# A change to a kernel

A Trainium2 kernel in raw Bass. Each change is traced through the code before it is run; then its result is given, and at the end why.

## The kernel

This version passes the check below. Parts that the changes do not touch are left out, as marked.

~~~python
from contextlib import ExitStack, contextmanager
import numpy as np
import concourse.bass as bass
from concourse import mybir
SUBLAYERS = range(0, 12)
ALU = mybir.AluOpType
ACT = mybir.ActivationFunctionType
AX = mybir.AxisListType
F32 = mybir.dt.float32
BF16 = mybir.dt.bfloat16
U8 = mybir.dt.uint8
P = 128
BATCH, SEQ, DIM = 8, 64, 256
TOK = BATCH * SEQ
TILES = TOK // P
KD = DIM // P
HEADS, HD = 16, 128
CTX, CDIM = 1601, 128
QT = HEADS * SEQ // P
# ... lines 20 to 22 left out
def unique(name):
    SERIAL[0] += 1
    return f"{name}_{SERIAL[0]}"
# ... lines 26 to 33 left out
def stage(nc, *names):
    with ExitStack() as ctx:
        sems = {n: ctx.enter_context(nc.semaphore(unique(n))) for n in names}
        with nc.Block() as block:
            yield block, sems
        release_cleared()
        for s in sems.values():
            nc.sync.sem_clear(s)
        release_later(ctx)
@contextmanager
def fetch(nc, *pairs):
    with ExitStack() as ctx:
        arrived = ctx.enter_context(nc.semaphore(unique("arrived")))
        for dst, src in pairs:
            nc.sync.dma_start(dst, src).then_inc(arrived, 16)
        def fetched(engine):
            engine.wait_ge(arrived, 16 * len(pairs))
        yield fetched
        nc.sync.sem_clear(arrived)
        release_later(ctx)
# ... lines 54 to 57 left out
        self.engine, self.semaphore, self.count = engine, semaphore, 0
# ... lines 59 to 67 left out
def layernorm(nc, M, residual_in=None):
    with ExitStack() as ctx:
        stats = ctx.enter_context(nc.sbuf_tensor(unique("ln_stats"), [P, TILES, 6], F32))
        mv = ctx.enter_context(nc.sbuf_tensor(unique("ln_mv"), [P, TILES, 2], F32))
        rstd = ctx.enter_context(nc.sbuf_tensor(unique("ln_rstd"), [P, TILES], F32))
        var = ctx.enter_context(nc.sbuf_tensor(unique("ln_var"), [P, 2, TILES], F32))
        with stage(nc, "ln_step", "ln_var", "ln_root", "ln_ready", "ln_turned") as (block, S):
            @block.vector
            def _(dve):
# ... lines 77 to 85 left out
                step(nc.vector.reciprocal(rstd[:, :], rstd[:, :]))
                refine(nc, step, rstd[:, :], var[:, 0, :], var[:, 1, :])
                for t in range(TILES):
                    nc.vector.tensor_scalar(M.XN[:, t, :], M.X[:, t, :], mv[:, t, 0:1], rstd[:, t:t + 1],
                                            ALU.subtract, ALU.mult).then_inc(S["ln_ready"], 1)
            @block.tensor
            def _(pe):
                for t in range(TILES):
                    pe.wait_ge(S["ln_ready"], t + 1)
                    for k in range(KD):
                        last = nc.tensor.transpose(M.bank[k][:, t * P:(t + 1) * P],
                                                   M.XN[:, t, k * P:(k + 1) * P], M.ident[:, :])
                last.then_inc(S["ln_turned"], 1)
            @block.scalar
            def _(act):
                act.wait_ge(S["ln_var"], 1)
                nc.scalar.sqrt(rstd[:, :], var[:, 0, :]).then_inc(S["ln_root"], 1)
# ... lines 103 to 193 stand in the diff
    N = HG * SEQ
    main = CTX - 16 if dca else CTX
    tiles = [(lo, min(main, lo + P)) for lo in range(0, main, P)]
    NT = len(tiles)
    SPAN = U * NT
    NG = U * BATCH
    NI = NG * NT
    SUB, EXP, VAL = NT + 3, NT + 4, NT + 5
    RING, BANKS, KEYS = 20, 3, 3 if norm else 2
    V_BANKS, M_BANKS = ((3, 7), (5, 6)) if kind == "mask" else ((3,), (5,))
    T_BANK, X_BANK = 4, 6
    HALF = 2 * BANK
    LEAD = {"mask": 0, "rms": SPAN + 4, "dca": SPAN}[kind]
    BY_ACT = (2, 5, 8, 11) if norm else range(NT)
    PAIRS = [range(a, min(a + 2, NT)) for a in range(0, NT, 2)]
    with ExitStack() as ctx:
        def sb(name, shape, dt=F32):
            return ctx.enter_context(nc.sbuf_tensor(unique(name), shape, dt))
# ... lines 212 to 214 left out
        if not dca:
            rows = sb("ctx_rows", [P, 2, NT, CDIM])
        if kind == "mask":
            hidden8, hidden = sb("hidden8", [P, BATCH, NT], U8), sb("hidden", [P, BATCH, NT])
        if norm:
            wk, ksq = sb("wk_sb", [P, HEADS * HD]), sb("ksq", [P, 2, HALF])
            rk, var, aid = (sb(n, [P, 3, NT, HEADS]) for n in ("rk", "key_var", "key_aid"))
        if dca:
            wkv, brow, gain, pair = M.wkv, M.krow, M.key_gain, M.pair
# ... lines 224 to 227 left out
        SLOTS = 3 if norm else 1
        with stage(nc, "first_in", "keys_in0", "keys_in1", "keys_in2", "rows_in0", "rows_in1", "ready", "scored", "by_act",
# ... lines 230 to 265 left out
            def _(sp):
                if kind == "mask":
                    sp.dma_start(hidden8[:, :, :], A["mask_rows"]).then_inc(S["first_in"], 16)
                if norm:
                    sp.dma_start(wk[:, :], W["Wk"]).then_inc(S["first_in"], 16)
                for s in range(BATCH):
                    if s >= KEYS:
                        if dca:
                            sp.wait_ge(S["projected"], NT * (s - KEYS + 1))
# ... lines 275 to 282 left out
            def _(pe):
                def project_half(v, s, t, half, lo, hi, bank):
# ... lines 285 to 288 left out
                    if v >= 2:
                        pe.wait_ge(S["squared"], v - 1 if v <= LEAD else v)
# ... lines 291 to 294 left out
                    last.then_inc(S["projected"], 1)
                def project_keys(s, t):
# ... lines 297 to 304 left out
                    nc.tensor.matmul(M.bank[X_BANK + t % 2][0:hi - lo, :], ctxT[:, s % KEYS, lo:hi], wkv[:, :],
                                     start=True, stop=True).then_inc(S["projected"], 1)
# ... lines 307 to 318 left out
                for i in STEPS:
                    if i == 0 and norm:
                        pe.wait_ge(S["squared"], LEAD)
# ... lines 322 to 380 left out
                    if g is not None:
                        pe.wait_ge(S["summed"], NT * (g + 1))
# ... lines 383 to 401 left out
            def _(act):
                def square_half(v, s, t, half, lo, hi, bank):
                    act.wait_ge(S["projected"], v + 1)
# ... lines 405 to 432 left out
                for i in STEPS:
# ... lines 434 to 443 left out
                    if 0 <= i - EXP < NI:
# ... lines 445 to 447 left out
                        bias = hidden[0:m, s, t:t + 1] if kind == "mask" else 0.0
                        nc.scalar.activation(x, x, ACT.Exp, bias=bias, scale=scale).then_inc(S["exped"], 1)
                    s = key_stats(i, 3 if dca else 1)
                    if s is not None:
                        act.wait_ge(S["var_ready"], s + 1)
                        nc.scalar.sqrt(rk[:, s % SLOTS, :, :], var[:, s % SLOTS, :, :]).then_inc(S["root_ready"], 1)
                    if 0 <= i < NI and i % NT in BY_ACT:
                        g, s, t, lo, hi, m = at(i)
                        act.wait_ge(S["scored"], i + 1)
                        if i >= RING:
                            act.wait_ge(S["valued"], i - RING + 1)
                            act.wait_ge(S["summed"], i - RING + 1)
                        if norm:
                            act.wait_ge(S["scaled"], s + 1)
                            for h in range(HG):
                                q, k = slice(h * SEQ, (h + 1) * SEQ), HG * (g % U) + h
                                last = nc.scalar.activation(probs[0:m, i % RING, q], M.bank[i % BANKS][0:m, q], ACT.Identity,
                                                            scale=rk[0:m, s % SLOTS, t, k:k + 1])
                            last.then_inc(S["by_act"], 1)
                        else:
                            nc.scalar.copy(probs[0:m, i % RING, :], M.bank[i % BANKS][0:m, :]).then_inc(S["by_act"], 1)
# ... lines 469 to 477 left out
            def _(dve):
                step = Chain(dve, S["step"])
                def reduce_half(v, s, t, half, lo, hi, bank):
                    dve.wait_ge(S["squared"], v + 1)
# ... lines 482 to 484 left out
                def bias_keys(s, t):
                    m = tiles[t][1] - tiles[t][0]
                    dve.wait_ge(S["projected"], NT * s + t + 1)
# ... lines 488 to 491 left out
                def reduce_keys(s, t):
                    m, n = tiles[t][1] - tiles[t][0], NT * s + t
                    dve.wait_ge(S["squared"], n + 1)
                    nc.vector.tensor_reduce(var[0:m, 0, t, :], ksq[0:m, n % 2, :].rearrange("p (h d) -> p h d", d=16),
                                            AX.X, ALU.add).then_inc(S["reduced"], 1)
                def mean_square(s):
                    y, width, eps = var[:, s % SLOTS, :, :], (HD if norm else 16), (1e-5 if norm else 1e-6)
                    dve.wait_ge(S["reduced"], (SPAN if norm else NT) * (s + 1))
                    nc.vector.tensor_scalar(y, y, 1.0 / width, eps, ALU.mult, ALU.add).then_inc(S["var_ready"], 1)
                def inverse_root(s):
                    y, v, x = (z[:, s % SLOTS, :, :] for z in (rk, var, aid))
                    dve.wait_ge(S["root_ready"], s + 1)
# ... lines 504 to 507 left out
                    nc.vector.tensor_tensor(y, y, x, ALU.mult).then_inc(S["scaled"], 1)
# ... lines 509 to 515 left out
                for i in STEPS:
# ... lines 517 to 523 left out
                    if 0 <= i < NI:
                        g, s, t, lo, hi, m = at(i)
                        x, bank, kept = top[0:m, g % 2, :], M.bank[i % BANKS][0:m, :], probs[0:m, i % RING, :]
                        if t not in BY_ACT:
                            dve.wait_ge(S["scored"], i + 1)
                            if i >= RING:
                                dve.wait_ge(S["valued"], i - RING + 1)
                                dve.wait_ge(S["summed"], i - RING + 1)
                            dve.wait_ge(S["scaled"], s + 1)
# ... lines 533 to 569 left out
                    if g is not None:
                        z = rest[:, g % 2, :]
                        dve.wait_ge(S["sum_turned"], g + 1)
                        nc.vector.tensor_reduce(z, turned, AX.X, ALU.add).then_inc(S["sum_ready"], 1)
                        if kind == "mask":
                            dve.wait_ge(S["sum_ready"], g + 1)
                            nc.vector.tensor_scalar(z, z, 1e-30, None, ALU.max).then_inc(S["sum_clamped"], 1)
                            dve.wait_ge(S["sum_clamped"], g + 1)
                        else:
                            dve.wait_ge(S["sum_ready"], g + 1)
# ... lines 580 to 584 left out
                        else:
                            nc.vector.reciprocal(z, z).then_inc(S["rest_ready"], 1)
# ... lines 587 to 600 left out
            def _(pool):
                def scale_keys(s, n):
                    pool.wait_ge(S["scaled"], s + 1)
# ... lines 604 to 608 left out
                for i in STEPS:
                    if 0 <= i - VAL < NI:
# ... lines 611 to 614 left out
                        if t == 0:
                            if g >= 2:
                                pool.wait_ge(S["sum_turned"], g - 1)
                            nc.gpsimd.tensor_copy(a, x).then_inc(S["summed"], 1)
                        else:
                            pool.wait_ge(S["summed"], j)
                            nc.gpsimd.tensor_tensor(a, a, x, ALU.add).then_inc(S["summed"], 1)
                    if key_pair(i, NT + 4):
                        scale_keys(*key_pair(i, NT + 4))
def heads_out(nc, M, wv, wo, kv_heads, fetched):
    with ExitStack() as ctx:
        def sb(name, shape, dt=F32):
            return ctx.enter_context(nc.sbuf_tensor(unique(name), shape, dt))
        oT = sb("oT", [P, 2, TOK])
        with stage(nc, "o_ready", "o_copied", "o_used", "sum_ready") as (block, S):
            @block.tensor
            def _(pe):
                fetched(pe)
                for h in range(HEADS + 1):
                    if h < HEADS:
                        if h >= 2:
                            pe.wait_ge(S["o_copied"], h - 1)
                        v = h * kv_heads // HEADS
                        nc.tensor.matmul(M.bank[h % 2], wv[:, v * HD:(v + 1) * HD], M.QT[:, :, h, :],
# ... lines 639 to 644 left out
                        last.then_inc(S["o_used"], 1)
            @block.scalar
            def _(act):
                for h in range(HEADS):
                    act.wait_ge(S["o_ready"], h + 1)
                    if h >= 2:
                        act.wait_ge(S["o_used"], h - 1)
                    nc.scalar.copy(oT[:, h % 2, :], M.bank[h % 2]).then_inc(S["o_copied"], 1)
            @block.vector
            def _(dve):
                dve.wait_ge(S["o_used"], HEADS)
                for t in range(TILES):
                    nc.vector.tensor_tensor(M.X[:, t, :], M.X[:, t, :], M.bank[2 + t][:, 0:DIM], ALU.add)
def cross_attention(nc, M, A, layer, kind):
    W = {n[len(layer) + 1:]: a for n, a in A.items() if n.startswith(layer + "_")}
# ... lines 660 to 666 stand in the diff
            context_columns(nc, M, A, kind, HD ** -0.5, W)
            heads_out(nc, M, wv, wo, kv_heads, fetched)
def products(nc, M, loads, items, fetched=None):
    NB = 4
    rank = []
    seen = {"act": 0, "dve": 0}
    for _, _, engine, _ in items:
        seen[engine] += 1
        rank.append(seen[engine])
    with stage(nc, "loaded", "product", "act_out", "dve_out", "act_step", "dve_step") as (block, S):
        out = {"act": S["act_out"], "dve": S["dve_out"]}
        @block.sync
        def _(sp):
            for dst, src in loads:
                sp.dma_start(dst, src).then_inc(S["loaded"], 16)
        @block.tensor
        def _(pe):
            if loads:
                pe.wait_ge(S["loaded"], 16 * len(loads))
            if fetched:
                fetched(pe)
            for n, (pairs, cols, engine, _) in enumerate(items):
                if n >= NB:
                    pe.wait_ge(out[items[n - NB][2]], rank[n - NB])
                for i, (lhsT, rhs) in enumerate(pairs):
                    rows = lhsT.shape[-1] if len(lhsT.shape) == 2 else P
# ... lines 693 to 695 left out
        def take(engine, me, step):
            if loads:
                engine.wait_ge(S["loaded"], 16 * len(loads))
            if fetched:
                fetched(engine)
# ... lines 701 to 707 left out
        def _(act):
            take(act, "act", Chain(act, S["act_step"]))
        @block.vector
        def _(dve):
            take(dve, "dve", Chain(dve, S["dve_step"]))
# ... lines 713 to 716 left out
def turn(nc, M, src, dst, width, bf=None):
    chunks = (width + P - 1) // P
    psum = M.bank if bf is None else M.bank16
    ident = M.ident if bf is None else M.ident16
    with stage(nc, "turned", "copied") as (block, S):
        @block.tensor
        def _(pe):
            for c in range(chunks):
                m = min(P, width - c * P)
                if c >= 4:
                    pe.wait_ge(S["copied"], c - 3)
                for t in range(TILES):
                    last = nc.tensor.transpose(psum[c % 4][0:m, t * P:(t + 1) * P],
                                               src[:, t, c * P:c * P + m], ident[:, :])
                last.then_inc(S["turned"], 1)
        @block.scalar
        def _(act):
            for c in range(chunks):
                m = min(P, width - c * P)
                act.wait_ge(S["turned"], c + 1)
                nc.scalar.copy(dst[0:m, c, :], psum[c % 4][0:m, 0:TOK]).then_inc(S["copied"], 1)
def spread_row(nc, dst, src, n):
    return dst, src.rearrange("(o d) -> o d", o=1).broadcast_to([P, n])
def rmsnorm(nc, M, src, dst, gain, width, eps):
    G = TILES * DIM // width
    with nc.sbuf_tensor(unique("square"), [P, TILES, DIM], F32) as sq, \
            nc.sbuf_tensor(unique("mean_square"), [P, 3, G], F32) as sums, \
# ... lines 744 to 746 left out
        ms, root, scratch = (sums[:, i, :] for i in range(3))
        @block.vector
        def _(dve):
# ... lines 750 to 752 left out
            nc.vector.tensor_scalar(ms, ms, 1.0 / width, eps, ALU.mult, ALU.add).then_inc(S["ms_ready"], 1)
            dve.wait_ge(S["root_ready"], 1)
# ... lines 755 to 762 left out
        def _(act):
            act.wait_ge(S["ms_ready"], 1)
            nc.scalar.sqrt(root, ms).then_inc(S["root_ready"], 1)
def silu(nc, x, scratch):
    with stage(nc, "tanh_ready", "step") as (block, S):
        @block.scalar
        def _(act):
            nc.scalar.activation(scratch, x, ACT.Tanh, scale=0.5).then_inc(S["tanh_ready"], 1)
        @block.vector
        def _(dve):
            step = Chain(dve, S["step"])
            dve.wait_ge(S["tanh_ready"], 1)
            step(nc.vector.tensor_scalar(scratch, scratch, 0.5, 0.5, ALU.mult, ALU.add))
            nc.vector.tensor_tensor(x, x, scratch, ALU.mult)
# ... lines 777 to 789 left out
def block_queries(nc, M, A, src, heads, dh):
    per = P // dh
    with nc.sbuf_tensor(unique("block_mask"), [P, per], F32) as mask:
        with stage(nc, "loaded") as (block, S):
            @block.sync
            def _(sp):
                sp.dma_start(mask[:, :], A[f"c_block{dh}"]).then_inc(S["loaded"], 16)
            @block.vector
            def _(dve):
                dve.wait_ge(S["loaded"], 16)
                for h in range(heads):
                    nc.vector.tensor_scalar(M.QT[:, h, :], src[:, h // per, :], mask[:, h % per:h % per + 1], None, ALU.mult)
def local_attention(nc, M, A, heads, dh, keys, values, keep, bias, decay, scale):
    units = [(t, g) for t in range(TILES) for g in range(heads // 4)]
    wide = dh == HD
    with ExitStack() as ctx:
        def sb(name, shape, dt=F32):
            return ctx.enter_context(nc.sbuf_tensor(unique(name), shape, dt))
# ... lines 808 to 813 left out
        with stage(nc, "loaded", "step", "s_ready", "s_read", "max_ready", "exp_ready", "p_ready", "turned",
                   "pT_ready", "o_ready", "o_copied") as (block, S):
            loads = [(table[:, 1, :], A[bias])] if bias else []
# ... lines 817 to 821 left out
            def _(sp):
                for dst, src in loads:
                    sp.dma_start(dst, src).then_inc(S["loaded"], 16)
# ... lines 825 to 865 left out
            def _(act):
                for u in range(len(units) + 2):
                    if u < len(units) and not decay:
                        act.wait_ge(S["max_ready"], u + 1)
                        for j in range(4):
                            nc.scalar.activation(s[:, u % 2, j, :], s[:, u % 2, j, :], ACT.Exp, bias=mx[:, u % 2, j:j + 1],
                                                 scale=scale, accum_out=tot[:, u % 2, j:j + 1]).then_inc(S["exp_ready"], 1)
# ... lines 873 to 935 left out
def wide_attention(nc, M, A, layer, kv, wq_src, wk_src, wv_src, wo_src, rotary, replace, rows=None, then=None):
    GROUPS, UNITS = 4, 16
    KV = kv // GROUPS
    scale = HD ** -0.5
    with ExitStack() as ctx:
        def sb(name, shape, dt=F32):
            return ctx.enter_context(nc.sbuf_tensor(unique(name), shape, dt))
        wq, wo = sb("w_q", [P, GROUPS, KD, 4 * HD]), sb("w_o", [P, HEADS, DIM])
        wk, wv = sb("w_k", [P, GROUPS, KD, KV * HD]), sb("w_v", [P, GROUPS, KD, KV * HD])
        QT, KT, V = sb("QT", [P, 2, 4, TOK]), sb("KT", [P, 2, KV, TOK]), sb("V", [P, 2, TILES, KV * HD])
# ... lines 946 to 990 left out
        with stage(nc, "projected", "act_took", "dve_took", "rotated", "s_ready", "s_read", "max_ready", "exp_ready", "p_ready",
                   "turned", "pT_ready", "o_ready", "o_copied", "out_ready", "added", "wo_in", "step") as (block, S):
            @block.sync
            def _(sp):
                load_group(1)
                sp.dma_start(wo[:, :, :], wo_src).then_inc(S["wo_in"], 16)
                for g in range(2, GROUPS):
                    load_group(g)
                if then:
                    then()
                sp.wait_ge(S["wo_in"], 16)
# ... lines 1002 to 1004 left out
            def _(pe):
                def project(x):
# ... lines 1007 to 1099 left out
            def _(act):
                def take(x):
# ... lines 1102 to 1109 left out
                    else:
# ... lines 1111 to 1113 left out
                        if rows:
                            last = nc.scalar.activation(dst, M.bank[c % 2], ACT.Identity,
                                                        bias=qk_bias[:, "qk".index(what), h:h + 1], scale=1.0)
# ... lines 1117 to 1119 left out
                def expose(u):
                    act.wait_ge(S["max_ready"], u + 1)
                    for j in range(4):
                        last = nc.scalar.activation(s[:, u % 2, j, :], s[:, u % 2, j, :], ACT.Exp, bias=mx[:, u % 2, j:j + 1],
                                                    scale=scale, accum_out=tot[:, u % 2, j:j + 1])
# ... lines 1125 to 1225 left out
def attention_L0(nc, M, A, then=None):
# ... lines 1227 to 1234 left out
def attention_L1(nc, M, A):
    H, D = 16, 16
    with ExitStack() as ctx:
        def sb(name, shape):
            return ctx.enter_context(nc.sbuf_tensor(unique(name), shape, F32))
# ... lines 1240 to 1247 left out
        fetched = ctx.enter_context(fetch(nc, (w[:, :, :], chunked(A["L1_attn_w_qkvT"])),
# ... lines 1249 to 1277 left out
            def _(act):
                act.wait_ge(S["diff"], 1)
                nc.scalar.activation(heads, heads, ACT.Exp, scale=D ** -0.5).then_inc(S["exped"], 1)
            @block.sync
            def _(sp):
                for t in range(TILES):
                    sp.wait_ge(S["o_ready"], t + 1)
                    for half in range(2):
                        sp.dma_start(A["scratch"][2 * t + half].rearrange("h n d -> n h d"),
                                     O[half * SEQ:(half + 1) * SEQ, t, :, :]).then_inc(S["scattered"], 16)
                sp.wait_ge(S["scattered"], 16 * BATCH)
                sp.dma_start(Y[:, :, :], A["scratch"].rearrange("b h n d -> (b h n d)").rearrange(
                    "(t p c) -> p t c", p=P, c=DIM)).then_inc(S["gathered"], 16)
                sp.wait_ge(S["gathered"], 16)
# ... lines 1292 to 1295 left out
    W = {n[8:]: a for n, a in A.items() if n.startswith("L2_attn_")}
    with ExitStack() as ctx:
        def sb(name, shape):
            return ctx.enter_context(nc.sbuf_tensor(unique(name), shape, F32))
        gain = sb("gain", [P, 2, DIM])
# ... lines 1301 to 1306 left out
        loads = [(w[:, :, i, :], chunked(W[n])) for i, n in enumerate(("Wq", "Wk", "Wv", "Wg"))]
# ... lines 1308 to 1311 left out
        fetched = ctx.enter_context(fetch(nc, *loads))
# ... lines 1313 to 1319 left out
            def _(dve):
                fetched_gains(dve)
# ... lines 1322 to 1324 left out
        M.O, M.V = sb("O", [P, TILES, DIM]), sb("V", [P, TILES, DIM])
# ... lines 1326 to 1352 left out
                def _(pe):
                    for t in range(TILES):
                        for c in range(KD):
                            last = nc.tensor.transpose(M.bank[t // 2][:, (t % 2) * DIM + c * P:(t % 2) * DIM + (c + 1) * P],
                                                       vT[:, c, t * P:(t + 1) * P], M.ident[:, :])
                    last.then_inc(S["turned"], 1)
                @block.scalar
                def _(act):
                    act.wait_ge(S["turned"], 1)
                    nc.scalar.copy(M.V[:, :, :].rearrange("p t d -> p (t d)"),
                                   M.psum[:, 0:2, :].rearrange("p a b -> p (a b)"))
# ... lines 1364 to 1368 left out
            def _(dve):
                nc.vector.tensor_tensor(xr[:, :, :], xr[:, :, :], gate[:, :, :], ALU.mult)
# ... lines 1371 to 1398 left out
def last_rows(nc, M, QN, ctxl, wkv, rowp, gain, heads8, four, own, vbias):
    with ExitStack() as ctx:
        def sb(name, shape):
            return ctx.enter_context(nc.sbuf_tensor(unique(name), shape, F32))
        kd, sq, st = sb("last_keys", [P, DIM]), sb("last_squares", [P, DIM]), sb("last_stat", [P, 3, HEADS])
# ... lines 1404 to 1406 left out
        with stage(nc, "repeated", "keys_out", "vals_out", "step", "var_ready", "root_ready", "keys_ready", "keys_turned", "keysT_ready",
# ... lines 1408 to 1442 left out
            def _(act):
# ... lines 1444 to 1446 left out
                nc.scalar.activation(kT[:, :, :].rearrange("p c k -> p (c k)"), M.bank[5][:, 0:KD * P], ACT.Identity,
                                     bias=gain[:, 1:2], scale=gain[:, 0:1]).then_inc(S["keysT_ready"], 1)
# ... lines 1449 to 1500 left out
def cross_attention_L2(nc, M, A):
    D = 16
    W = {n[9:]: a for n, a in A.items() if n.startswith("L2_xattn_")}
    with ExitStack() as ctx:
        def sb(name, shape, where=ctx):
            return where.enter_context(nc.sbuf_tensor(unique(name), shape, F32))
        M.QT = sb("QT", [P, BATCH, HEADS, SEQ])
        M.OT = M.XNT
        M.wkv, M.krow = sb("wkv", [P, 2 * DIM]), sb("krow", [P, DIM])
        M.key_gain, M.pair = sb("key_gain", [P, 2]), sb("pair", [P, 32])
        wo, row = sb("wo", [P, KD, DIM]), sb("bo", [P, DIM])
        with ExitStack() as early:
            QN = sb("QN", [P, KD, TOK], early)
            q, sq = (sb(n, [P, TILES, DIM], early) for n in ("q", "sq"))
# ... lines 1515 to 1524 left out
            loads = [(w[:, :, :], chunked(W["Wq"])), spread_row(nc, qrow[:, :], W["bq"], DIM),
# ... lines 1526 to 1531 left out
            fetched = early.enter_context(fetch(nc, *loads))
# ... lines 1533 to 1559 left out
                def _(act):
                    act.wait_ge(S["var_ready"], 1)
                    nc.scalar.sqrt(st[:, 1, :], st[:, 1, :]).then_inc(S["root_ready"], 1)
            turn(nc, M, q, QN, DIM)
            with stage(nc, "copied") as (block, S):
                def spread(c, h):
                    return M.QT[:, :, 8 * c + h, :], QN[:, c, :].rearrange("p (b q) -> p b q", b=BATCH), heads8[:, h:h + 1]
                @block.vector
                def _(dve):
                    for h in range(8):
                        dst, src, keep = spread(0, h)
                        nc.vector.tensor_scalar(dst, src, keep, None, ALU.mult)
                @block.scalar
                def _(act):
                    for h in range(8):
                        dst, src, keep = spread(1, h)
                        nc.scalar.activation(dst, src, ACT.Copy, scale=keep)
# ... lines 1577 to 1587 left out
def choose(nc, M, lower, fetched, logits, chosen, E, K):
    with ExitStack() as ctx:
        def sb(name, shape):
            return ctx.enter_context(nc.sbuf_tensor(unique(name), shape, F32))
        before, same = sb("before", [P, E, E]), sb("same", [P, E, E])
# ... lines 1593 to 1606 left out
class ExpertWeights:
    E, F = 32, 96
    def __init__(self, nc, A, ctx, semaphores):
        E, F = self.E, self.F
        self.nc, self.A = nc, A
        def sb(name, shape):
            return ctx.enter_context(nc.sbuf_tensor(unique(name), shape, F32))
# ... lines 1614 to 1621 left out
    def issue(self):
        E, F, A = self.E, self.F, self.A
# ... lines 1624 to 1640 left out
def ffn_L0(nc, M, A, W):
    E, F, K = 32, 96, 6
    BLOCKS = 9
    N = TILES * BLOCKS
    with ExitStack() as ctx:
        def sb(name, shape):
            return ctx.enter_context(nc.sbuf_tensor(unique(name), shape, F32))
        score, mix, tot, chosen = sb("score", [P, TILES, E]), sb("mix", [P, TILES, E]), sb("tot", [P, TILES]), sb("chosen", [P, TILES, E])
        before, same = sb("before", [P, E, E]), sb("same", [P, E, E])
# ... lines 1650 to 1655 left out
        with stage(nc, "logits", "sigmoids", "gated", "upped", "tanhed", "shaped", "formed", "weighed", "turned", "kept", "downed",
                   "added", "step") as (block, S):
            @block.tensor
            def _(pe):
                def project(n):
                    t, b = divmod(n, BLOCKS)
                    m = width(n)
                    for w, base, done in ((W.gate, 0, S["gated"]), (W.up, 2, S["upped"])):
                        if n >= 2:
                            pe.wait_ge(S["formed"], n - 1)
                        for k in range(KD):
                            last = nc.tensor.matmul(M.bank[base + n % 2][:, 0:m], M.XNT[:, k, t * P:(t + 1) * P],
                                                    w[:, k, 4 * F * b:4 * F * b + m], start=k == 0, stop=k == KD - 1)
                        last.then_inc(done, 1)
# ... lines 1670 to 1703 left out
            def _(act):
                act.wait_ge(S["logits"], 1)
                nc.scalar.activation(score[:, :, :], M.bank[4][:, 0:TILES * E].rearrange("p (t e) -> p t e", t=TILES), ACT.Tanh,
                                     scale=0.5).then_inc(S["sigmoids"], 1)
                for n in range(N + 1):
                    if n < N:
# ... lines 1710 to 1712 left out
                        nc.scalar.activation(tanh[:, n % 2, 0:width(n)], M.bank[n % 2][:, 0:width(n)], ACT.Tanh,
                                             scale=0.5).then_inc(S["tanhed"], 1)
# ... lines 1715 to 1771 left out
def attention_and_experts_L0(nc, M, A):
    with ExitStack() as ctx, ExitStack() as semaphores:
        W = ExpertWeights(nc, A, ctx, semaphores)
# ... lines 1775 to 1778 left out
def quantise(nc, M, x, q, back, width):
    with nc.sbuf_tensor(unique("level"), [P, TILES], F32) as level, \
            nc.sbuf_tensor(unique("scaled"), [P, TILES, width], F32) as y, stage(nc, "step") as (block, S):
# ... lines 1782 to 1795 left out
def ternary(nc, M, wT, w16, level, chunks, width, fetched=None):
    n = P * chunks * width
    with nc.sbuf_tensor(unique("w_sum"), [P, 2], F32) as s, \
            nc.sbuf_tensor(unique("w_part"), [P, chunks * width // 64], F32) as part, \
            stage(nc, "step", "summed", "total") as (block, S):
        @block.vector
        def _(dve):
# ... lines 1803 to 1807 left out
            nc.vector.tensor_reduce(s[:, 0:1], part[:, :], AX.X, ALU.add).then_inc(S["summed"], 1)
# ... lines 1809 to 1816 left out
        def _(pe):
            pe.wait_ge(S["summed"], 1)
            nc.tensor.matmul(M.bank[0][:, 0:1], M.ones[:, :], s[:, 0:1], start=True, stop=True).then_inc(S["total"], 1)
def ffn_L1(nc, M, A):
    HID = 4 * DIM
    with ExitStack() as ctx:
        def sb(name, shape, dt=F32):
            return ctx.enter_context(nc.sbuf_tensor(unique(name), shape, dt))
# ... lines 1825 to 1829 left out
        fetched = ctx.enter_context(fetch(
# ... lines 1831 to 1838 left out
        turn(nc, M, q, qT, DIM, bf=True)
# ... lines 1840 to 1842 left out
            def _(dve):
                for i in range(2):
                    nc.vector.tensor_scalar(s[:, i, :], back[:, :], level[:, i:i + 1], None, ALU.mult)
        def scaled(i, t, lo):
# ... lines 1847 to 1852 left out
        with nc.sbuf_tensor(unique("tanh"), [P, TILES, HID], F32) as tanh:
# ... lines 1854 to 1856 left out
            def _(dve):
                nc.vector.tensor_tensor(gv[0][:, :, :], gv[0][:, :, :], gv[1][:, :, :], ALU.mult)
        h16, hT = sb("h16", [P, TILES, HID], BF16), sb("hT", [P, 8, TOK], BF16)
        quantise(nc, M, gv[0], h16, back, HID)
        turn(nc, M, h16, hT, HID, bf=True)
        with stage(nc, "step") as (block, S):
            @block.vector
            def _(dve):
                nc.vector.tensor_scalar(s[:, 2, :], back[:, :], level[:, 2:3], None, ALU.mult)
# ... lines 1866 to 1871 left out
def ffn_L2(nc, M, A):
    E, R = 8, 64
    with ExitStack() as ctx:
        def sb(name, shape):
            return ctx.enter_context(nc.sbuf_tensor(unique(name), shape, F32))
# ... lines 1877 to 1885 left out
        fetched = ctx.enter_context(fetch(
# ... lines 1887 to 1892 left out
            def _(dve):
                step = Chain(dve, S["step"])
                step(nc.vector.tensor_reduce(red[:, 0, :], logits[:, :, :], AX.X, ALU.max))
                nc.vector.tensor_tensor(ex[:, :, :], logits[:, :, :], red[:, 0, :].unsqueeze(2).broadcast_to([P, TILES, E]),
                                        ALU.subtract).then_inc(S["diff"], 1)
                dve.wait_ge(S["exped"], 1)
                step(nc.vector.tensor_reduce(red[:, 1, :], ex[:, :, :], AX.X, ALU.add))
                step(nc.vector.reciprocal(red[:, 1, :], red[:, 1, :]))
                step(nc.vector.tensor_scalar(red[:, 1, :], red[:, 1, :], 1.0 / R, None, ALU.mult))
                nc.vector.tensor_tensor(chosen[:, :, :], chosen[:, :, :], red[:, 1, :].unsqueeze(2).broadcast_to([P, TILES, E]), ALU.mult)
            @block.scalar
            def _(act):
                act.wait_ge(S["diff"], 1)
                nc.scalar.activation(ex[:, :, :], ex[:, :, :], ACT.Exp).then_inc(S["exped"], 1)
# ... lines 1907 to 1913 left out
def ffn_L3(nc, M, A):
    E = 8
    with ExitStack() as ctx:
        def sb(name, shape):
            return ctx.enter_context(nc.sbuf_tensor(unique(name), shape, F32))
# ... lines 1919 to 1926 left out
        loads = [spread_row(nc, brow[:, :], A["L3_ffn_expert_b"].rearrange("e d -> (e d)"), E * DIM)]
# ... lines 1928 to 1930 left out
        fetched = ctx.enter_context(fetch(nc, *loads))
# ... lines 1932 to 1936 left out
            def _(dve):
                nc.vector.tensor_scalar(chosen[:, :, :], chosen[:, :, :], 0.5, None, ALU.mult)
# ... lines 1939 to 1948 left out
def build(nc, A, out):
    with ExitStack() as ctx:
        def sb(name, shape, dt=F32):
            return ctx.enter_context(nc.sbuf_tensor(unique(name), shape, dt))
        M = Memory()
        M.nc = nc
        M.X, M.XN, M.XNT = sb("X", [P, TILES, DIM]), sb("XN", [P, TILES, DIM]), sb("XNT", [P, KD, TOK])
        M.ident, M.ident16 = sb("ident", [P, P]), sb("ident16", [P, P], BF16)
        M.ones, M.eps = sb("ones", [P, P]), sb("eps", [P, 1])
        M.psum = ctx.enter_context(nc.psum_tensor("psum", [P, 8, BANK], F32))
        M.bank = [M.psum[:, i, :] for i in range(8)]
        M.bank16 = [b.bitcast(BF16) for b in M.bank]
        x_rows = A["x"].rearrange("b s d -> (b s) d").rearrange("(t p) d -> p t d", p=P)
        out_rows = out.rearrange("b s d -> (b s) d").rearrange("(t p) d -> p t d", p=P)
        with stage(nc, "loaded") as (block, S):
            @block.sync
            def _(sp):
                sp.dma_start(M.X[:, :, :], x_rows).then_inc(S["loaded"], 16)
                sp.dma_start(M.ident[:, :], A["c_ident"]).then_inc(S["loaded"], 16)
                sp.wait_ge(S["loaded"], 32)
            @block.vector
            def _(dve):
                dve.wait_ge(S["loaded"], 32)
                nc.vector.tensor_copy(M.ident16[:, :], M.ident[:, :])
                nc.vector.memset(M.ones[:, :], 1.0)
                nc.vector.memset(M.eps[:, :], 1e-5)
        for n in SUBLAYERS:
            SUB[n](nc, M, A)
        with stage(nc, "stored") as (block, S):
            @block.sync
            def _(sp):
                sp.dma_start(out_rows, M.X[:, :, :]).then_inc(S["stored"], 16)
                sp.wait_ge(S["stored"], 16)
SUB = [
    lambda nc, M, A: cross_attention(nc, M, A, "L0_xattn", "rms"), attention_and_experts_L0, lambda nc, M, A: None,
    lambda nc, M, A: cross_attention(nc, M, A, "L1_xattn", "mask"), attention_L1, ffn_L1,
    cross_attention_L2, attention_L2, ffn_L2,
    lambda nc, M, A: cross_attention(nc, M, A, "L3_xattn", "mask"), attention_L3, ffn_L3,
]
def constants():
    row = np.arange(P)
    f32 = np.float32
    sel = (np.arange(HEADS)[:, None, None] == 2 * np.arange(QT)[None, :, None] + (row // SEQ)[None, None, :])
    same = row[:, None] // SEQ == row[None, :] // SEQ
    later = row[None, :] > row[:, None]
    C = {"c_ident": np.eye(P, dtype=f32), "c_sel": sel.astype(f32),
         "c_causal": np.where(same & ~later, 0.0, NEG).astype(f32),
# ... lines 1996 to 2001 stand in the diff
    for d in (16, 32):
        C[f"c_block{d}"] = (row[:, None] // d == np.arange(P // d)[None, :]).astype(f32)
    pos = (np.arange(TOK) % SEQ).astype(f32)
    for d in (128, 32):
        half = d // 2
        if d == 128:
            freq = np.power(f32(10000.0), -np.arange(half, dtype=f32) / f32(half)).astype(f32)
        else:
            freq = (f32(1.0) / np.power(f32(10000.0), np.arange(0, d, 2, dtype=f32) / f32(d))).astype(f32)
        angle = (freq[row % half][:, None] * pos[None, :]).astype(f32).astype(np.float64)
        C[f"c_cs{d}"] = np.stack([np.cos(angle), np.sin(angle)], 1).astype(f32)
        rot = np.zeros((P, P), f32)
        for m in range(P):
            low = m % d < half
            rot[m + half if low else m - half, m] = -1.0 if low else 1.0
        C[f"c_rot{d}"] = rot
    gamma = 1.0 - np.exp2(-5.0 - np.arange(8))
    diff = row[:, None] % SEQ - row[None, :] % SEQ
    dec = np.where((same & ~later)[:, None, :], gamma[None, :, None] ** np.maximum(diff, 0)[:, None, :], 0.0)
    C["c_decay"] = (dec * 32 ** -0.5).astype(f32)
    for e in (8, 32):
        C[f"c_lower{e}"] = np.tril(np.ones((e, e), f32), -1).reshape(-1)
    return C
def kernel(**inputs):
# ... lines 2026 to 2028 left out
    laid = {n: np.ascontiguousarray(a) for n, a in inputs.items()}
    laid["mask_BxS2_bf1"] = laid["mask_BxS2_bf1"].view(np.uint8)
    for n in ("L0_xattn", "L1_xattn", "L3_xattn"):
        w = laid[n + "_Wk"]
        laid[n + "_WkT"] = np.ascontiguousarray(w.reshape(CDIM, -1, HD).transpose(2, 1, 0))
    for n in ("L1_attn_w_qkv", "L1_attn_w_proj", "L3_attn_Q_b", "L3_attn_K_b", "L1_ffn_gate_w", "L1_ffn_val_w",
              "L1_ffn_out_w", "L2_ffn_Wr"):
        laid[n + "T"] = np.ascontiguousarray(laid[n].T)
    laid["L2_ffn_AT"] = np.ascontiguousarray(laid["L2_ffn_A"].reshape(-1, DIM).T)
    laid["L2_ffn_BT"] = np.ascontiguousarray(laid["L2_ffn_B"].transpose(0, 2, 1).reshape(-1, DIM))
    for n, v in (("key", "kn"), ("last", "kn_dca")):
        laid[f"L2_{n}_gain"] = np.ascontiguousarray(
            np.stack([np.tile(laid[f"L2_xattn_{v}_{c}"], P // 16) for c in "wb"], 1))
    for n in ("W", "b"):
        both = np.concatenate([laid[f"L2_xattn_{n}k"], laid[f"L2_xattn_{n}v"]], -1).reshape(-1, HEADS, 2, 16)
        both = both.transpose(0, 2, 1, 3).reshape(-1, 2 * DIM)
# ... lines 2045 to 2047 left out
    ctx = laid["ctx_1024"]
# ... lines 2049 to 2057 left out
    arrays, A = {}, {}
    for n, a in laid.items():
        arrays["in_" + n] = a
        A[n] = nc.dram_tensor("in_" + n, a.shape, mybir.dt.from_np(a.dtype), kind="ExternalInput").ap()
    A["scratch"] = nc.dram_tensor("scratch", (BATCH, HEADS, SEQ, 16), F32, kind="Internal").ap()
# ... lines 2063 to 2066 left out
~~~

## The check

Each version is built for the chip and then run in the instruction-level simulator with its race detector on. The run must end, and the outputs must be finite and agree with the reference within bounds. A version can fail by a data race, a semaphore race, a deadlock, NaN or inf, wrong values, a read of memory that it has not written, or a refusal by the build. The simulator fills memory that was never written with NaN and refuses most reads of bytes that still belong to an earlier tile. The race detector takes semaphore waits and drains, with what follows from them, as order. Queue order serves between TensorE's matmuls and transposes, except in the row-tile case below; on another engine it does not order a compute instruction's write after an earlier compute instruction's read, whatever the distance. It also counts as data races, when nothing orders them, two engines on one PSUM bank and 32-partition quadrant, reads included; two matmuls from different row tiles of one tiling mode into one bank and quadrant; and two Pool instructions in which different Q7 cores both read or both write the same 16 partitions, the cores being counted from each operand's start partition. A wait on an engine's compute instruction covers its earlier compute instructions. Most reads of SBUF or PSUM bytes last written under another tensor's name are refused, padding included.

## Change 1, to the kernel above

~~~diff
--- before.py
+++ after.py
@@ -103,91 +103,139 @@
                 act.wait_ge(S["ln_turned"], 1)
                 for k in range(KD):
                     nc.scalar.copy(M.XNT[:, k, :], M.bank[k][:, :])
-def head_queries(nc, M, A, Wq, WkT, kv_heads, g_q=None, g_k=None):
-    norm = g_q is not None
+def head_queries(nc, M, A, Wq, WkT, kv_heads):
     with ExitStack() as ctx:
         def sb(name, shape, dt=F32):
             return ctx.enter_context(nc.sbuf_tensor(unique(name), shape, dt))
         wq = sb("wq_sb", [P, KD, HEADS * HD])
         wkT = sb("wkT_sb", [P, kv_heads, CDIM])
-        g = sb("gain", [P, 4])
         q = sb("q_head", [P, 2, TOK])
-        sq = sb("q_square", [P, 2, TOK])
-        root = sb("q_root", [P, 2, TOK])
-        loads = [(wq[:, :, :], Wq.rearrange("(k p) f -> p k f", p=P)), (wkT[:, :, :], WkT)]
-        if norm:
-            loads += [(g[:, 0:1], g_q.rearrange("(p o) -> p o", o=1)), (g[:, 1:2], g_k.rearrange("(p o) -> p o", o=1))]
-        fetched = ctx.enter_context(fetch(nc, *loads))
+        fetched = ctx.enter_context(fetch(nc, (wq[:, :, :], Wq.rearrange("(k p) f -> p k f", p=P)), (wkT[:, :, :], WkT)))
         layernorm(nc, M)
-        with stage(nc, "step", "q_ready", "q_read", "sq_ready", "sum_ready", "root_ready", "qn_ready", "out_ready",
-                   "out_copied") as (block, S):
+        with stage(nc, "q_ready", "q_read", "out_ready", "out_copied") as (block, S):
+            @block.tensor
+            def _(pe):
+                fetched(pe)
+                for n in range(HEADS + 2):
+                    if n < HEADS:
+                        if n >= 2:
+                            pe.wait_ge(S["q_read"], n - 1)
+                        for k in range(KD):
+                            last = nc.tensor.matmul(M.bank[n % 2], wq[:, k, n * HD:(n + 1) * HD], M.XNT[:, k, :],
+                                                    start=k == 0, stop=k == KD - 1)
+                        last.then_inc(S["q_ready"], 1)
+                    if n >= 2:
+                        h = n - 2
+                        pe.wait_ge(S["q_read"], h + 1)
+                        if h >= 2:
+                            pe.wait_ge(S["out_copied"], h - 1)
+                        nc.tensor.matmul(M.bank[4 + h % 2], wkT[:, h * kv_heads // HEADS, :], q[:, h % 2, :],
+                                         start=True, stop=True).then_inc(S["out_ready"], 1)
+            @block.scalar
+            def _(act):
+                for h in range(HEADS):
+                    act.wait_ge(S["out_ready"], h + 1)
+                    nc.scalar.copy(M.QT[:, :, h, :], M.bank[4 + h % 2].rearrange(
+                        "p (b q) -> p b q", b=BATCH)).then_inc(S["out_copied"], 1)
+            @block.vector
+            def _(dve):
+                for h in range(HEADS):
+                    dve.wait_ge(S["q_ready"], h + 1)
+                    if h >= 2:
+                        dve.wait_ge(S["out_ready"], h - 1)
+                    nc.vector.tensor_copy(q[:, h % 2, :], M.bank[h % 2]).then_inc(S["q_read"], 1)
+def normalised_queries(nc, M, A, Wq, WkT, g_q, g_k):
+    BATCHES = HEADS // 4
+    with ExitStack() as ctx:
+        def sb(name, shape):
+            return ctx.enter_context(nc.sbuf_tensor(unique(name), shape, F32))
+        wq, wkT, pick = sb("wq_sb", [P, KD, HEADS * HD]), sb("wkT_sb", [P, HEADS, CDIM]), sb("row_pick", [P, 4, P])
+        g, q, sq, root = sb("gain", [P, 4]), sb("q_head", [P, 2, TOK]), sb("q_square", [P, 8, TOK]), sb("q_root", [P, 2, TOK])
+        fetched = ctx.enter_context(fetch(
+            nc, (wq[:, :, :], Wq.rearrange("(k p) f -> p k f", p=P)), (wkT[:, :, :], WkT), (pick[:, :, :], A["c_row_pick"]),
+            (g[:, 0:1], g_q.rearrange("(p o) -> p o", o=1)), (g[:, 1:2], g_k.rearrange("(p o) -> p o", o=1))))
+        layernorm(nc, M)
+        with stage(nc, "step", "projected", "q_ready", "squared", "summed", "rooted", "inverted", "folded", "kept", "spread",
+                   "scaled") as (block, S):
             @block.tensor
             def _(pe):
                 def project(h):
                     if h >= 2:
-                        pe.wait_ge(S["q_read"], h - 1)
+                        pe.wait_ge(S["q_ready"], h - 1)
                     for k in range(KD):
                         last = nc.tensor.matmul(M.bank[h % 2], wq[:, k, h * HD:(h + 1) * HD], M.XNT[:, k, :],
                                                 start=k == 0, stop=k == KD - 1)
-                    last.then_inc(S["q_ready"], 1)
-                def squares(h):
-                    pe.wait_ge(S["sq_ready"], h + 1)
-                    nc.tensor.matmul(M.bank[2 + h % 2], M.ones[:, :], sq[:, h % 2, :], start=True,
-                                     stop=True).then_inc(S["sum_ready"], 1)
+                    last.then_inc(S["projected"], 1)
                 def fold(h):
-                    pe.wait_ge(S["qn_ready"] if norm else S["q_read"], h + 1)
+                    pe.wait_ge(S["q_ready"], h + 1)
                     if h >= 2:
-                        pe.wait_ge(S["out_copied"], h - 1)
-                    nc.tensor.matmul(M.bank[4 + h % 2], wkT[:, h * kv_heads // HEADS, :], q[:, h % 2, :],
-                                     start=True, stop=True).then_inc(S["out_ready"], 1)
+                        pe.wait_ge(S["kept"], h - 1)
+                    nc.tensor.matmul(M.bank[4 + h % 2], wkT[:, h, :], q[:, h % 2, :], start=True, stop=True).then_inc(S["folded"], 1)
+                def sum_squares(b):
+                    pe.wait_ge(S["squared"], 4 * b + 4)
+                    if b >= 2:
+                        pe.wait_ge(S["rooted"], b - 1)
+                    for j in range(4):
+                        last = nc.tensor.matmul(M.bank[2 + b % 2][32 * j:32 * j + 32, :], M.ones[:, 0:32],
+                                                sq[:, (4 * b + j) % 8, :], start=True, stop=True)
+                    last.then_inc(S["summed"], 1)
+                def spread(h):
+                    pe.wait_ge(S["inverted"], h // 4 + 1)
+                    if h >= 2:
+                        pe.wait_ge(S["scaled"], h - 1)
+                    nc.tensor.matmul(M.bank[6 + h % 2], pick[:, h % 4, :], root[:, h // 4 % 2, :], start=True,
+                                     stop=True).then_inc(S["spread"], 1)
                 fetched(pe)
-                for h in range(HEADS + 2):
-                    if h < HEADS:
-                        project(h)
-                    if norm and 1 <= h <= HEADS:
-                        squares(h - 1)
-                    if h >= 2:
-                        fold(h - 2)
+                for n in range(HEADS + 7):
+                    if n < HEADS:
+                        project(n)
+                    if n % 4 == 0 and 1 <= n // 4 <= BATCHES:
+                        sum_squares(n // 4 - 1)
+                    if 1 <= n <= HEADS:
+                        fold(n - 1)
+                    if n >= 7:
+                        spread(n - 7)
             @block.scalar
             def _(act):
-                def out(h):
-                    act.wait_ge(S["out_ready"], h + 1)
-                    nc.scalar.copy(M.QT[:, :, h, :], M.bank[4 + h % 2].rearrange(
-                        "p (b q) -> p b q", b=BATCH)).then_inc(S["out_copied"], 1)
-                for h in range(HEADS + 2):
-                    if norm and h < HEADS:
-                        act.wait_ge(S["q_ready"], h + 1)
-                        nc.scalar.square(sq[:, h % 2, :], M.bank[h % 2]).then_inc(S["sq_ready"], 1)
-                    if norm and 1 <= h <= HEADS:
-                        act.wait_ge(S["sum_ready"], h)
-                        nc.scalar.activation(root[:, (h - 1) % 2, :], M.bank[2 + (h - 1) % 2], ACT.Sqrt,
-                                             bias=M.eps[:, 0:1], scale=1.0 / HD).then_inc(S["root_ready"], 1)
-                    if h >= 2:
-                        out(h - 2)
+                for n in range(HEADS + 2):
+                    if n < HEADS:
+                        act.wait_ge(S["projected"], n + 1)
+                        if n >= 8:
+                            act.wait_ge(S["summed"], n // 4 - 1)
+                        nc.scalar.square(sq[:, n % 8, :], M.bank[n % 2]).then_inc(S["squared"], 1)
+                    if n % 4 == 0 and 1 <= n // 4 <= BATCHES:
+                        b = n // 4 - 1
+                        act.wait_ge(S["summed"], b + 1)
+                        if b >= 2:
+                            act.wait_ge(S["spread"], 4 * (b - 1))
+                        nc.scalar.activation(root[:, b % 2, :], M.bank[2 + b % 2], ACT.Sqrt, bias=M.eps[:, 0:1],
+                                             scale=1.0 / HD).then_inc(S["rooted"], 1)
+                    if 1 <= n <= HEADS:
+                        act.wait_ge(S["folded"], n)
+                        nc.scalar.copy(M.QT[:, :, n - 1, :], M.bank[4 + (n - 1) % 2].rearrange(
+                            "p (b q) -> p b q", b=BATCH)).then_inc(S["kept"], 1)
             @block.vector
             def _(dve):
                 step = Chain(dve, S["step"])
                 fetched(dve)
-                if norm:
-                    step(nc.vector.tensor_tensor(g[:, 2:3], g[:, 0:1], g[:, 1:2], ALU.mult))
-                for h in range(HEADS + 1):
-                    if norm and h >= 1:
-                        n = h - 1
-                        dve.wait_ge(S["root_ready"], n + 1)
-                        dve.wait_ge(S["q_read"], n + 1)
-                        step(nc.vector.reciprocal(root[:, n % 2, :], root[:, n % 2, :]))
-                        nc.vector.tensor_tensor(q[:, n % 2, :], q[:, n % 2, :], root[:, n % 2, :],
-                                                ALU.mult).then_inc(S["qn_ready"], 1)
-                    if h < HEADS:
-                        dve.wait_ge(S["q_ready"], h + 1)
-                        if h >= 2:
-                            dve.wait_ge(S["out_ready"], h - 1)
-                        if norm:
-                            dve.wait_ge(S["sq_ready"], h + 1)
-                            nc.vector.tensor_scalar(q[:, h % 2, :], M.bank[h % 2], g[:, 2:3], None,
-                                                    ALU.mult).then_inc(S["q_read"], 1)
-                        else:
-                            nc.vector.tensor_copy(q[:, h % 2, :], M.bank[h % 2]).then_inc(S["q_read"], 1)
+                step(nc.vector.tensor_tensor(g[:, 2:3], g[:, 0:1], g[:, 1:2], ALU.mult))
+                for n in range(HEADS + 7):
+                    if n < HEADS:
+                        dve.wait_ge(S["squared"], n + 1)
+                        if n >= 2:
+                            dve.wait_ge(S["folded"], n - 1)
+                        nc.vector.tensor_scalar(q[:, n % 2, :], M.bank[n % 2], g[:, 2:3], None, ALU.mult).then_inc(S["q_ready"], 1)
+                    if n % 4 == 1 and 1 <= n // 4 <= BATCHES:
+                        b = n // 4 - 1
+                        dve.wait_ge(S["rooted"], b + 1)
+                        nc.vector.reciprocal(root[:, b % 2, :], root[:, b % 2, :]).then_inc(S["inverted"], 1)
+                    if n >= 7:
+                        h = n - 7
+                        x = M.QT[:, :, h, :]
+                        dve.wait_ge(S["spread"], h + 1)
+                        dve.wait_ge(S["kept"], h + 1)
+                        nc.vector.tensor_tensor(x, x, M.bank[6 + h % 2].rearrange("p (b q) -> p b q", b=BATCH),
+                                                ALU.mult).then_inc(S["scaled"], 1)
 def context_columns(nc, M, A, kind, scale, W):
     norm, dca = kind == "rms", kind == "dca"
     U, HG = 2, 8
@@ -660,7 +708,10 @@
     kv_heads = W["Wk"].shape[1] // HD
     with ExitStack() as ctx:
         M.QT = ctx.enter_context(nc.sbuf_tensor(unique("QT"), [P, BATCH, HEADS, SEQ], F32))
-        head_queries(nc, M, A, W["Wq"], W["WkT"], kv_heads, W.get("gq"), W.get("gk"))
+        if kind == "rms":
+            normalised_queries(nc, M, A, W["Wq"], W["WkT"], W["gq"], W["gk"])
+        else:
+            head_queries(nc, M, A, W["Wq"], W["WkT"], kv_heads)
         wv = ctx.enter_context(nc.sbuf_tensor(unique("wv_sb"), [P, kv_heads * HD], F32))
         wo = ctx.enter_context(nc.sbuf_tensor(unique("wo_sb"), [P, HEADS, DIM], F32))
         with fetch(nc, (wv[:, :], W["Wv"]), (wo[:, :, :], W["Wo"].rearrange("(h p) m -> p h m", p=P))) as fetched:
@@ -1996,6 +2047,10 @@
          "c_pair": np.where(same, 0.0, NEG).astype(f32),
          "c_keep": (same & ~later).astype(f32),
          "c_replace": np.where(same & later, -1.0e5 * HD ** 0.5, np.where(same, 0.0, NEG)).astype(f32)}
+    pick = np.zeros((P, 4, P), f32)
+    for j in range(4):
+        pick[32 * j, j, :] = 1.0
+    C["c_row_pick"] = pick
     C["c_pair_heads"] = (row[:, None] // SEQ == np.arange(32)[None, :] // 16).astype(f32)
     C["c_four_heads"] = (row[:, None] // 32 == np.arange(64)[None, :] // 16).astype(f32)
     C["c_own_rows"] = np.where(row[:, None] // SEQ == np.arange(32)[None, :] // 16, 0.0, NEG).astype(f32)
~~~

### Trace

1. The diff, hunk by hunk.
 - `head_queries` loses its norm path. It keeps `q_ready`, `q_read`, `out_ready`, `out_copied`, banks 0/1 and 4/5, and `q`.
 - New `normalised_queries`: `pick` [P,4,P], `sq` with 8 slots, `root` with 2 slots, banks 0/1 (project), 2/3 (square sums by quadrant), 4/5 (fold), 6/7 (spread), and eleven semaphores.
 - `cross_attention` selects by `kind == "rms"`.
 - `constants` gains `c_row_pick`, with ones in row 32j of plane j.

2. `head_queries`. PE trip n projects n after `q_read >= n-1`, then folds n-2 after `q_read >= n-1`. At n=2: `q_read >= 1`, project into bank 0, `fold` head 0. DVE h=2 needs `q_ready >= 3` and `out_ready >= 1`, both from PE trip 2, which itself needs only DVE head 0. At n=17, head 15 folds after `q_read >= 16` and `out_copied >= 14`. The removed `fetched(dve)` guarded only `g`, and DVE now reads only PSUM. This closes.

3. Operands of the fetch. Five pairs give a wait of 80, which PE and DVE both make. `wkT` [P,16,128] takes `L0_xattn_WkT`, whose transpose gives (128, kv_heads, 128). The rms path loads `wk` as [P, HEADS*HD] from `Wk`, so kv_heads is 16 and the shapes agree. `A["c_row_pick"]` is (128,4,128), matching `pick`. The line that merges `constants()` into the inputs is left out; the new key enters the same `C` as `c_ident`. Where `gq` and `gk` exist is also not printed; the rms kind uses them as direct keys.

4. Space. Per partition: `wq` 16 KiB, `wkT` 8, `pick` 2, `q` 4, `sq` 16, `root` 4, QT 32, X/XN/XNT 12. That is about 94 KiB plus small constants, far below 208 KiB. Closed.

5. Banks 0/1. Is there a moment with two engines on one bank? PE project(n) waits `q_ready >= n-1`, so DVE has read head n-2. DVE read it only after `squared >= n-1`, so ACT had finished too. ACT's square(n) follows `projected >= n+1`, and DVE's read of the same bank follows `squared >= n+1`. For n=2: project(2) waits `q_ready >= 1`; ACT square(2); DVE after `squared >= 3`. The three are strictly in turn.

6. `sq` ring. Square(8) writes slot 0 after `summed >= 1`, and batch 0 read slots 0..3. Square(11) also waits for 1; square(12) waits for 2, and batch 1 read slots 4..7; square(15) waits for 2. `sum_squares(b)` waits `squared >= 4b+4`: 4, 8, 12, 16. Its increment is on the last of four matmuls, which covers the earlier ones. Closed.

7. Sum matmuls. `M.ones[:, 0:32]` is K=128, M=32; the output is [32,512] at partitions 0, 32, 64, 96, one bank wide. Is the start at 96 legal? The Trainium skill's TensorE page takes the column tile from the output's start partition, with 0/32/64/96 accepted. All four use the same full row tile, so no row-tile clash exists. Each has `start=True`; does one clear another? The skill's PSUM page bounds the zero region to the bank and the written quadrants, and each is a one-matmul group anyway. All 128 partitions of the bank are written, so ACT's read of [P,512] sees no unwritten bytes.

8. Banks 2/3 and `root`. PE batch 2 (n=12) rewrites bank 2 after `rooted >= 1`; batch 3 rewrites bank 3 after `rooted >= 2`. ACT's Sqrt for b waits `summed >= b+1`. For b=2 it rewrites root slot 0 after `spread >= 4`, that is heads 0..3, exactly the readers of slot 0. For b=3 it waits `spread >= 8`. DVE's reciprocal touched the slot earlier, but every spread waited `inverted`, so that order follows. The reciprocal waits `rooted >= b+1`, and PE's spread(h) waits `inverted >= h//4+1`: h=3 needs 1, h=4 needs 2, h=15 needs 4.

9. `q` and banks 4/5. DVE writes slot n%2 after `folded >= n-1`, so fold(n-2) has read it. Fold(h) waits `q_ready >= h+1` and, for the bank, `kept >= h-1`, ACT's copy of h-2. ACT copies head n-1 after `folded >= n`. Final fold(15) at PE n=16 waits `q_ready >= 16` and `kept >= 14`. Closed.

10. Banks 6/7 and QT. Spread(h) waits `scaled >= h-1`, DVE's read of h-2. DVE waits `spread >= h+1` and `kept >= h+1`, then multiplies QT head h in place with one SBUF and one PSUM input, both [P,8,64]; only one PSUM tensor input, which is legal. ACT writes other heads of QT at the same time, in disjoint bytes, as [:, :, h, :] separates heads.

11. Deadlock, by trips.
 - PE n=4: project(4) needs DVE head 2; sum batch 0 needs square(3); fold(3) needs DVE head 3. All come from earlier trips.
 - ACT n=4: square(4), Sqrt b=0 after PE's sum at n=4, copy of head 3 after fold(3).
 - DVE n=5: scale 5 needs `squared >= 6`, which ACT reaches in trip 5 after PE project(5); then the reciprocal of batch 0.
 - PE n=7: spread(0) needs `inverted >= 1`, DVE trip 5. DVE trip 7 scales q 7, then waits for spread(0) of PE trip 7, which needs DVE trip 6 at most through fold(6).
 - ACT n=12: square(12) needs `summed >= 2` (PE n=8); Sqrt b=2 needs `spread >= 4` (PE n=10). PE at 10 needs only `scaled >= 2`, DVE trip 8.
 - ACT n=16: Sqrt b=3 needs `spread >= 8`, PE n=14, whose inputs are DVE trip 12 and `inverted >= 2`. PE n=16 sums batch 3 with `squared >= 16` before it.
 - DVE n=17: reciprocal b=3. PE n=19 spreads head 12 with `inverted >= 4`. PE n=22 spreads 15 with `scaled >= 14`; DVE n=22 finishes.
 At n=20 and 21, n//4 is 5, outside 1..4, so no extra batch runs. No cycle.

12. Values. Row 32j of the bank holds the column sums of squares of head 4b+j. Sqrt takes sum/128 + 1e-5 and the reciprocal inverts it. The spread product is root[32(h%4), n] on every partition; the other rows are finite, so zero times them adds nothing. Fold contracts the head dimension per token column, so a factor per token commutes with it, while `g` varies over the contracted rows and is still applied before. The old formula results.

13. Semaphores. Each name is incremented by one engine only, and the clears come after the Block in `stage`. `g[:,2:3]` goes through `step`, the form the removed code used before the same scalar read; Chain's body is left out, but `silu` reads `scratch` directly after a `step` too. `M.ones` and `M.eps` are set in `build`'s first stage.

14. Weighing. No fault was found. The riskiest access is ACT's overwrite of `root[:, b % 2, :]` while spreads may still read it; `act.wait_ge(S["spread"], 4 * (b - 1))` closes it. The residual risk is a builder objection to the matmul output at partition 96, which the TensorE page speaks against. The forecast is a pass.

Verdict before the run: it passes the check (chance of passing: 89 in 100).

### Result

The version passed the check. It also gave the right result on a Trainium2 chip.

## Why change 1 passed

A near version failed with a data race:

~~~text
PsumBankConflict: PSUM bank conflict (core 0): Activation READ(psum) and the earlier DVE READ(psum) both use PSUM bank 0, partitions 0-31, and nothing orders them: the earlier instruction is DVE instruction #23 and engine Activation is only synchronized with DVE instructions through #21.
[cut]
~~~

From that version to this one:

~~~diff
--- before.py
+++ after.py
@@ -163,5 +163,4 @@
                     if h >= 2:
                         pe.wait_ge(S["q_ready"], h - 1)
-                        pe.wait_ge(S["squared"], h - 1)
                     for k in range(KD):
                         last = nc.tensor.matmul(M.bank[h % 2], wq[:, k, h * HD:(h + 1) * HD], M.XNT[:, k, :],
@@ -223,5 +222,5 @@
                 for n in range(HEADS + 7):
                     if n < HEADS:
-                        dve.wait_ge(S["projected"], n + 1)
+                        dve.wait_ge(S["squared"], n + 1)
                         if n >= 2:
                             dve.wait_ge(S["folded"], n - 1)
~~~

The easiest place to break is the shared read of banks 0/1: ACT runs `nc.scalar.square(sq[:, n % 8, :], M.bank[n % 2])` and DVE scales the same bank into `q`. The DVE wait `dve.wait_ge(S["squared"], n + 1)` puts ACT's read of head n before DVE's. In the other direction, `project(n+2)` waits `q_ready >= n+1`, and ACT's next square on that bank waits for that projection.

The near version let DVE start on `projected`, the event ACT also waits for. Nothing then ordered the two reads. Its extra PE wait on `squared` protected only the bank's next overwrite, which is why dropping it is safe once DVE waits on `squared`: `q_ready` now implies it. The message reports an Activation read and a DVE read of bank 0, partitions 0-31, unordered; it gives no source lines, but a head's square and its scale are the only ACT and DVE reads of bank 0 in this stage that the near version leaves unordered, and the new DVE wait orders exactly those.

The rule is stated by the message and the Trainium skill's PSUM page alike: two engines on one bank and quadrant collide, reads against reads included. Batch sums, the `root` and `sq` rings and the spread are held by their own waits. This version also gave the right result on the chip.

The trace in hindsight. Step 5 decided it: it named both readers of banks 0/1 and the `squared` wait between them.

Step 11 has a false line: "PE at 10 needs only `scaled >= 2`". Before the spread, that trip also needs `q_ready >= 10` (DVE trip 9) and `kept >= 8` in `fold(9)`, and the spread needs `inverted >= 1`. Likewise "PE n=14, whose inputs are DVE trip 12" omits `fold(13)`, which needs `q_ready >= 14`, DVE trip 13. Both come before the ACT trips concerned, so no cycle follows.

Step 3 rested on the left-out merge of `constants()` and the unseen `gq`/`gk`, step 13 on Chain's left-out body. The pass settles these, and the matmul output at partition 96 doubted in step 14.

To carry over. When a change has ACT and DVE both read the same matmul output in one PSUM bank and quadrant, check that one read is ordered after the other's completion, as by a wait of one reader on the other; a shared wait on the matmul, or a wait placed only on the next overwrite, does not by itself order those two reads.
